# Prologue: decay row loaded and transposed on its own, ahead of the ln_w and b1 rows

A Trainium2 kernel in raw Bass, reviewed for correctness before it was run.

## The reference

~~~python
import numpy as np
import jax
import jax.numpy as jnp
def _softmax(x, axis=-1):
    return jax.nn.softmax(x, axis=axis)
def _gelu(x):
    return jax.nn.gelu(x, approximate=True)
def _silu(x):
    return jax.nn.silu(x)
def _sigmoid(x):
    return jax.nn.sigmoid(x)
def _layernorm(x, axis=-1, eps=1e-05):
    m = jnp.mean(x, axis=axis, keepdims=True)
    v = jnp.var(x, axis=axis, keepdims=True)
    return (x - m) / jnp.sqrt(v + eps)
def _scatter_add(tgt, idx, src, axis=0):
    return tgt.at[idx].add(src)
def _segment_sum(src, seg, n):
    return jax.ops.segment_sum(src, seg, n)
kernel_name = 'mk_seq_postln_d1_jaxref_r4_cb6094'
def setup_inputs(seed: int=0):
    np.random.seed(seed)
    _w = jnp.asarray
    def _L0_attn_setup():
        import jax, jax.numpy as jnp
        import numpy as np
        B, T, D = (4, 1024, 256)
        def _rmsnorm(y, w):
            return y * jax.lax.rsqrt(jnp.mean(y * y, axis=-1, keepdims=True) + 1e-06) * w
        key = jax.random.key(seed)
        ks = jax.random.split(key, 6)
        std = np.sqrt(2.0 / D).astype(np.float32)
        return {'x': jax.random.normal(ks[0], (B, T, D), dtype=jnp.float32), 'Wr': jax.random.normal(ks[1], (D, D), dtype=jnp.float32) * std, 'Wk': jax.random.normal(ks[2], (D, D), dtype=jnp.float32) * std, 'Wv': jax.random.normal(ks[3], (D, D), dtype=jnp.float32) * std, 'Wo': jax.random.normal(ks[4], (D, D), dtype=jnp.float32) * std, 'decay': jnp.ones((D,), dtype=jnp.float32) * 0.99, 'ln_w': jnp.ones((D,), dtype=jnp.float32)}
    _L0_attn_in = _L0_attn_setup()
    def _L0_ffn_setup():
        import jax, jax.numpy as jnp
        import numpy as np
        def _binarize(w):
            alpha = jax.lax.stop_gradient(jnp.mean(jnp.abs(w), axis=1, keepdims=True))
            bw = alpha * jnp.sign(w)
            return w + jax.lax.stop_gradient(bw - w)
        key = jax.random.key(seed)
        k1, k2, k3, k4, k5 = jax.random.split(key, 5)
        D, H = (256, 1024)
        x = jax.random.normal(k1, (64, 196, D), dtype=jnp.float32)
        w1 = jax.random.normal(k2, (H, D), dtype=jnp.float32) * 0.02
        b1 = jax.random.normal(k3, (H,), dtype=jnp.float32) * 0.02
        w2 = jax.random.normal(k4, (D, H), dtype=jnp.float32) * 0.02
        b2 = jax.random.normal(k5, (D,), dtype=jnp.float32) * 0.02
        return {'x': x, 'w1': w1, 'b1': b1, 'w2': w2, 'b2': b2}
    _L0_ffn_in = _L0_ffn_setup()
    _d = {'L0_attn_x': _L0_attn_in['x'], 'L0_attn_Wr': _L0_attn_in['Wr'], 'L0_attn_Wk': _L0_attn_in['Wk'], 'L0_attn_Wv': _L0_attn_in['Wv'], 'L0_attn_Wo': _L0_attn_in['Wo'], 'L0_attn_decay': _L0_attn_in['decay'], 'L0_attn_ln_w': _L0_attn_in['ln_w'], 'L0_ffn_w1': _L0_ffn_in['w1'], 'L0_ffn_b1': _L0_ffn_in['b1'], 'L0_ffn_w2': _L0_ffn_in['w2'], 'L0_ffn_b2': _L0_ffn_in['b2']}
    _x0 = _d['L0_attn_x']
    _d['L0_attn_x'] = jax.random.normal(jax.random.fold_in(jax.random.key(seed), 1), (8, 2048, 256), dtype=_x0.dtype)
    del _x0
    return _d
def reference(L0_attn_x, L0_attn_Wr, L0_attn_Wk, L0_attn_Wv, L0_attn_Wo, L0_attn_decay, L0_attn_ln_w, L0_ffn_w1, L0_ffn_b1, L0_ffn_w2, L0_ffn_b2):
    def _L0_attn_ref(x, Wr, Wk, Wv, Wo, decay, ln_w):
        import jax, jax.numpy as jnp
        import numpy as np
        B, T, D = (4, 1024, 256)
        def _rmsnorm(y, w):
            return y * jax.lax.rsqrt(jnp.mean(y * y, axis=-1, keepdims=True) + 1e-06) * w
        Bsz, Tlen, Dm = x.shape
        r = jax.nn.sigmoid(jnp.einsum('btd,ed->bte', x, Wr))
        k = jnp.einsum('btd,ed->bte', x, Wk)
        v = jnp.einsum('btd,ed->bte', x, Wv)
        dec = jax.nn.sigmoid(decay)
        log_decay = jnp.log(jnp.clip(dec, 1e-07))
        t = jnp.arange(Tlen, dtype=x.dtype)[:, None]
        scale = jnp.exp(t * log_decay[None, :])
        kv = k * v
        cum = jnp.cumsum(kv / jnp.clip(scale, 1e-10)[None], axis=1)
        state = cum * scale[None]
        y = _rmsnorm(r * state, ln_w)
        return jnp.einsum('btd,ed->bte', y, Wo)
    def _L0_ffn_ref(x, w1, b1, w2, b2):
        import jax, jax.numpy as jnp
        import numpy as np
        def _binarize(w):
            alpha = jax.lax.stop_gradient(jnp.mean(jnp.abs(w), axis=1, keepdims=True))
            bw = alpha * jnp.sign(w)
            return w + jax.lax.stop_gradient(bw - w)
        bw1 = _binarize(w1)
        h = jnp.einsum('bsd,hd->bsh', x, bw1) + b1
        h = jax.nn.gelu(h, approximate=False)
        bw2 = _binarize(w2)
        out = jnp.einsum('bsh,dh->bsd', h, bw2) + b2
        return out
    x = L0_attn_x
    x = _layernorm(x + _L0_attn_ref(x, L0_attn_Wr, L0_attn_Wk, L0_attn_Wv, L0_attn_Wo, L0_attn_decay, L0_attn_ln_w), axis=-1)
    x = _layernorm(x + _L0_ffn_ref(x, L0_ffn_w1, L0_ffn_b1, L0_ffn_w2, L0_ffn_b2), axis=-1)
    return x
_drawn_inputs = setup_inputs
def setup_inputs(seed=0):
    import zlib
    import numpy as np
    out = dict(_drawn_inputs(seed))
    spreads = {'L0_attn_decay': (0.9900000095367432, 0.2), 'L0_attn_ln_w': (1.0, 0.2)}
    factors = {'L0_ffn_b1': 8.0, 'L0_ffn_b2': 2.923}
    for name, (base, spread) in spreads.items():
        noise = np.random.default_rng([zlib.crc32(name.encode()), seed]).standard_normal(out[name].shape)
        drawn = base * np.exp(spread * noise) if base else spread * noise
        out[name] = jnp.asarray(drawn.astype(out[name].dtype))
    for name, factor in factors.items():
        out[name] = (out[name] * factor).astype(out[name].dtype)
    return out
~~~

## The kernel before

This version passed the check below.

Parts that the change does not touch are left out, as marked.

~~~python
import concourse.bass as bass
from concourse import mybir
from contextlib import ExitStack
P = 128
def postln_layer_kernel(nc, x, Wr, Wk, Wv, Wo, decay, ln_w, w1, b1, w2, b2, out):
    fp32, fp16, bf16 = mybir.dt.float32, mybir.dt.float16, mybir.dt.bfloat16
    ALU, ACT, AX = mybir.AluOpType, mybir.ActivationFunctionType, mybir.AxisListType
    B, T, D = x.shape
    H = w1.shape[0]
    CH = 512
    CPB = T // CH
    NCH = B * CPB
    TT = CH // P
    DC = D // P
    HC = H // P
    TOP = 16384.0
    X1S = 2048.0
    YTOP = 32768.0
    HTOP = 32768.0
    TINY_ROOT = 1e-15
    TINY = 1e-30
    EPS_RMS, EPS_LN = 1e-6, 1e-5
    CLIP_SCALE, LOG_CLIP = 1e-10, 23.025850929940457
    CLIP_DEC = 1e-7
# ... lines 25 to 27 left out
    with ctx:
        def sb(name, shape, dt=fp32):
            return ctx.enter_context(nc.sbuf_tensor(name, shape, dt))
        def sem(name):
            return ctx.enter_context(nc.semaphore(name))
        ident = sb("ident", [P, P])
        ones_col = sb("ones_col", [P, 1])
        quarters = sb("quarters", [P, TT])
# ... lines 36 to 46 left out
        alpha2_row = sb("alpha2_row", [P, TT // 2, D])
        diag = sb("diag", [P, DC, P])
        fold = sb("fold", [P, TT, P // TT])
        quarter = sb("quarter", [P, TT, TT])
        y_part = sb("y_part", [P, TT, TT])
        ms_all = sb("ms_all", [P, TT, TT])
        x_sq = sb("x_sq", [P, TT, D], bf16)
        hid_scale = sb("hid_scale", [P, 1])
        decay_f = sb("decay_f", [P, DC, CH])
        clip_g = sb("clip_g", [P, DC, T])
        w_inv = sb("w_inv", [P, 3])
        proj_in = sb("proj_in", [P, 3, DC, D])
        wo_in = sb("wo_in", [P, DC, D])
        w1_in = sb("w1_in", [P, HC, D])
        w2_in = sb("w2_in", [P, DC, H])
        w1_sgn = sb("w1_sgn", [P, HC, D], fp16)
        w2_sgn = sb("w2_sgn", [P, DC, H], fp16)
        steps = sb("steps", [P, T])
        rows = sb("rows", [2 * DC + HC, P])
        rows_c = sb("rows_c", [P, 2 * DC + HC])
        lnw_c = rows_c[:, DC:2 * DC]
        b1c = rows_c[:, 2 * DC:2 * DC + HC]
        dec_c = sb("dec_c", [P, 2, DC])
        log_clip = sb("log_clip", [P, 1])
        w_max = sb("w_max", [P, 6])
        w_scl = sb("w_scl", [P, 6])
        lnw_scl = sb("lnw_scl", [P, DC])
        alpha1 = sb("alpha1", [P, HC])
        alpha2 = sb("alpha2", [P, DC])
        hid_bound = sb("hid_bound", [P, 2, HC])
        x_in = [sb(f"x_in{n}", [P, TT, D]) for n in range(CPB)]
        x_scl = sb("x_scl", [P, CPB, 5])
        x_root = sb("x_root", [P, 1])
        x_st = sb("x_st", [P, 2, TT, D], fp16)
        x_t = sb("x_t", [P, 2, TT, DC, P], fp16)
        x_hi, x_lo = x_t[:, 0], x_t[:, 1]
        r_tanh = sb("r_tanh", [P, DC, CH])
# ... lines 84 to 123 left out
        z_t = w1_in[:, 0:TT, :]
        y_second = x1_st[:, :, :, :].rearrange("p s tt d -> p (s tt d)").bitcast(fp32).rearrange(
            "p (c t) -> p c t", c=DC)
        ps_o = ctx.enter_context(nc.psum_tensor("ps_o", [P, 2, CH], fp32))
        ps_f = ctx.enter_context(nc.psum_tensor("ps_f", [P, 2, CH], fp32))
        ps_r = ctx.enter_context(nc.psum_tensor("ps_r", [P, 3, CH], fp32))
        ps_s = ctx.enter_context(nc.psum_tensor("ps_s", [P, CH], fp32))
        f1_bank = [ps_f[:, 0, :], ps_f[:, 1, :], ps_r[:, 2, :]]
        NF = len(f1_bank)
        proj_bank = [ps_o[:, 0, :], ps_o[:, 1, :], ps_f[:, 0, :]]
        o_tok = ps_o[:, :, :].rearrange("p a (b d) -> p (a b) d", d=D)
        z_bank = [t[:, n, 0:D] for t in (ps_o, ps_r) for n in range(2)]
        o_last = ps_r[:, 0:2, :].rearrange("p a (b d) -> p (a b) d", d=D)
        x_bank, x_split = [ps_r[:, 1:3, :], ps_o, ps_f], [(x_hi, x_lo), (x1_hi, x1_lo), (x_hi, x_lo)]
        ps_sums = ps_s[:, 0:TT * TT]
        ps_bounds = ps_s[:, TT * TT:TT * TT + DC + 1]
        bounds_16 = bounds[:, :].bitcast(bf16)[:, 1::2]
        ps_wmax = ps_s[:, TT * TT + DC + 1:TT * TT + DC + 7]
        ps_rows = ps_s[:, P // 2:P // 2 + 2 * DC + HC]
        ps_womax = ps_f[:, 0, 0:2]
        ps_arow = ps_s[:, CH - D:CH]
        w_max_16 = w_max[:, :].bitcast(bf16)[:, 1::2]
        s_proj_in = [sem(f"proj_in_s{n}") for n in range(3)]
        s_wo_in, s_w1_in, s_w2_in = (sem(n) for n in ("wo_in_s", "w1_in_s", "w2_in_s"))
        s_rows_in, s_rows_t, s_rows, s_b2_in = (sem(n) for n in ("rows_in_s", "rows_t_s", "rows_s", "b2_in_s"))
        s_zeroed, s_ident, s_const = sem("zeroed_s"), sem("ident_s"), sem("const_s")
        s_wmax, s_wsum = sem("wmax_s"), sem("wsum_s")
        s_setup_pe, s_setup_ev, s_setup_v, s_setup_a = (sem(n) for n in ("setup_pe", "setup_ev", "setup_v", "setup_a"))
        s_sgn, s_sgn2, s_ready = sem("sgn_s"), sem("sgn2_s"), sem("weights_ready_s")
        s_w1T, s_w2T = sem("w1T_s"), sem("w2T_s")
        s_winv, s_wscl, s_proj_hi, s_alpha = sem("winv_s"), sem("wscl_s"), sem("proj_hi_s"), sem("alpha_s")
        s_clip, s_exp, s_clip_pool = sem("clip_s"), sem("exp_s"), sem("clip_pool_s")
        s_alpha2 = sem("alpha2_s")
        s_lnw, s_wo_hi = sem("lnw_s"), sem("wo_hi_s")
        s_passed = [sem("passed_pool_s"), sem("passed_dve_s")]
        s_x_in = [sem(f"x_in_s{n}") for n in range(CPB)]
        s_xscl, s_xun = sem("xscl_s"), sem("xun_s")
        s_xtmp = sem("xtmp_s")
        s_tx, s_xh, s_xl, s_xt = sem("tx_s"), sem("xh_s"), sem("xl_s"), sem("xt_s")
        s_proj, s_r, s_kg, s_kvg = sem("proj_s"), sem("r_s"), sem("kg_s"), sem("kvg_s")
        s_scan, s_y, s_ysq, s_ysqs = sem("scan_s"), sem("y_s"), sem("ysq_s"), sem("ysqs_s")
        s_yq, s_yq2, s_yscl, s_yinv2, s_yh, s_yl = (sem(n) for n in (
            "yq_s", "yq2_s", "yscl_s", "yinv2_s", "yh_s", "yl_s"))
        s_bounds, s_xbounds = sem("bounds_s"), sem("xbounds_s")
# ... lines 168 to 190 left out
                    step(b * CPB + j, b, j, NCH)
            for j in range(CPB):
                step((B - 1) * CPB + j, B - 1, j, CPB - j)
        def flat(t):
            return t.rearrange("p tt dc t -> p tt (dc t)")
        def banks(t):
            return t.rearrange("p a (b d) -> p (a b) d", d=D)
        def tile_groups(left):
            n = HC // 2 if left > 2 else 1
            return [slice(h, h + n) for h in range(0, HC, n)]
        POOL_TILES = [[2, 3], [1, 3, 5, 6]]
        ACT_TILES = [[h for h in range(HC) if h not in tiles] for tiles in POOL_TILES]
        pairs = [slice(h, h + 2) for h in range(0, HC, 2)]
        block = ctx.enter_context(nc.Block())
        @block.sync
        def _(sp):
            def load(c, b, j):
                sp.dma_start(x_in[j][:, :, :], x_v[c]).then_inc(s_x_in[j], 16)
            for row, w in ((0, decay), (DC, ln_w), (2 * DC, b1)):
                n = HC if row == 2 * DC else DC
                sp.dma_start(rows[row:row + n, :], w.rearrange("(c p) -> c p", p=P)).then_inc(s_rows_in, 16)
            load(0, 0, 0)
            for n, w in enumerate((Wk, Wv, Wr)):
                sp.dma_start(proj_in[:, n], w.rearrange("(c p) d -> p c d", p=P)).then_inc(s_proj_in[n], 16)
            load(1, 0, 1)
            sp.dma_start(wo_in[:, :, :], Wo.rearrange("(c p) d -> p c d", p=P)).then_inc(s_wo_in, 16)
            sp.dma_start(w1_in[:, :, :], w1.rearrange("(c p) d -> p c d", p=P)).then_inc(s_w1_in, 16)
            sp.dma_start(w2_in[:, :, :], w2.rearrange("(c p) h -> p c h", p=P)).then_inc(s_w2_in, 16)
            load(2, 0, 2)
            for n in range(CPB):
                sp.sem_inc(s_stored[n], 16)
            sp.sem_inc(s_zout, TT)
            sp.sem_inc(s_xt, 16)
            sp.sem_inc(s_x1t, 16)
            sp.sem_inc(s_zadd, 1)
            sp.dma_start(b2_row[:, :, :], b2.rearrange("(o n d) -> o n d", o=1, n=1).to_broadcast(
                [P, TT, D])).then_inc(s_b2_in, 16)
            load(3, 0, 3)
            sp.wait_ge(s_sgn, 1)
            sp.dma_start(w1T[:, :, :, :].rearrange("p hc dc t -> p (hc dc) t"),
                         w1_sgn[:, :, :].rearrange("p hc d -> p (hc d)"), transpose=True).then_inc(s_w1T, 16)
            sp.wait_ge(s_sgn2, 1)
            sp.dma_start(w2T[:, :, :, :].rearrange("p dc hc t -> p (dc hc) t"),
                         w2_sgn[:, :, :].rearrange("p dc h -> p (dc h)"), transpose=True).then_inc(s_w2T, 16)
            def transpose(dst, src):
                return sp.dma_start(dst[:, :, :, :, :].rearrange("p s tt dc t -> p (s tt dc) t"),
                                    src[:, :, :, :].rearrange("p s tt d -> p (s tt d)"), transpose=True)
            def step(i, b, j, left):
                if left > 4:
                    sp.wait_ge(s_u, TT * i + TT)
                    load(i + 4, b + 1, j)
                if left > 2:
                    sp.wait_ge(s_x1l, i + 2)
                    sp.wait_ge(s_f1, HC * i + HC)
                    sp.sem_inc(s_issued, 1)
                    transpose(x1_t, x1_st).then_inc(s_x1t, 16)
                if left > 3:
                    sp.wait_ge(s_xl, i + 4)
                    sp.wait_ge(s_proj, 6 * i + 18)
                    sp.sem_inc(s_issued, 1)
                    transpose(x_t, x_st).then_inc(s_xt, 16)
                if left == 1:
                    for part in (slice(0, 2), slice(2, 3), slice(3, TT)):
                        if part.stop <= TT // 2:
                            sp.wait_ge(s_zout, TT * i + TT + part.stop)
                        else:
                            sp.wait_ge(s_zlast, part.stop - TT // 2)
                        sp.dma_start(out_v[i][:, part], res[j][:, part, :]).then_inc(s_stored[j], 16)
            steps_of(sp, lambda: None, step)
            for n in range(CPB):
                sp.wait_ge(s_stored[n], 16 + 16 * B + (32 if n == CPB - 1 else 0))
        @block.tensor
        def _(pe):
            def transposes(dst, src, c, tts=range(TT)):
                for tt in tts:
                    for dc in range(DC):
                        last = nc.tensor.transpose(banks(dst)[:, tt, dc * P:(dc + 1) * P],
                                                   src[:, tt, dc * P:(dc + 1) * P], ident[:, :])
                return last
            def TX(c, b, j, first=False, slot=0):
# ... lines 271 to 275 left out
            def R(c, first, looped=True, ecs=range(DC), slot=0, ms=range(3)):
# ... lines 277 to 281 left out
                for ec in ecs:
                    for m in ms:
# ... lines 284 to 296 left out
                        for w, xx in ((proj_hi, x_split[slot][0]), (proj_hi, x_split[slot][1]),
# ... lines 298 to 302 left out
                            for dc in range(DC):
                                last = nc.tensor.matmul(ps_r[:, m, :], w[:, m, dc, ec * P:(ec + 1) * P],
                                                        xx[:, :, dc, :], start=(n == 0), stop=(n == 3 * DC - 1))
                                n += 1
                        last.then_inc(s_proj, 1)
            def sum_rows(c):
                pe.wait_ge(s_ypart, c + 1)
                nc.tensor.matmul(ps_sums, fold[:, :, :].rearrange("p q t -> p (q t)"),
                                 y_part[:, :, :].rearrange("p tt q -> p (tt q)"), start=True,
                                 stop=True).then_inc(s_sums, 1)
            def O(c, k, last_chunk=False):
                dst = o_last if last_chunk else o_tok
                pe.wait_ge(s_yq, c + 1)
                if k == 0:
# ... lines 317 to 322 left out
                def high(tt):
                    for dc in range(DC):
                        for n, w in enumerate((wo_hi, wo_lo)):
                            nc.tensor.matmul(dst[:, tt, :], y_hi[:, dc, tt * P:(tt + 1) * P], w[:, dc, :],
                                             start=(dc == 0 and n == 0), stop=False)
                def low(tt):
                    for dc in range(DC):
                        last = nc.tensor.matmul(dst[:, tt, :], y_lo[:, dc, tt * P:(tt + 1) * P], wo_hi[:, dc, :],
                                                start=False, stop=(dc == DC - 1))
                    return last
# ... lines 333 to 343 left out
            def T1(c, j, first):
                if not first:
                    pe.wait_ge(s_gelu, HC * c)
                for tt in range(TT):
                    pe.wait_ge(s_x1, TT * c + tt + 1)
                    last = transposes(ps_f[:, :, :], res[j], c, (tt,))
                last.then_inc(s_t1, 1)
            def F1(c, left, tiles=range(HC), moved=False, gates=2, sums_of=None):
# ... lines 352 to 355 left out
                for hc in tiles:
# ... lines 357 to 366 left out
                    for dc in range(DC):
                        for n, xx in enumerate((x1_hi, x1_lo)):
                            last = nc.tensor.matmul(f1_bank[hc % NF], w1T[:, hc, dc, :],
                                                    xx[:, :, dc, :], start=(dc == 0 and n == 0),
                                                    stop=(dc == DC - 1 and n == 1))
# ... lines 372 to 375 left out
            def idle_products(bank, n):
                for _ in range(n):
                    nc.tensor.transpose(bank[:, 0:P], ident[:, :], ident[:, :])
            def sum_xbound(c):
                pe.wait_ge(s_xsq, c + 1)
                nc.tensor.matmul(ps_bounds[:, DC:DC + 1], ones_16[:, :], bounds_16[:, DC:DC + 1], start=True,
                                 stop=True).then_inc(s_xbounds, 1)
            def sum_bounds(c, left):
# ... lines 384 to 388 left out
                if left > 3:
                    pe.wait_ge(s_xtmp, c + 2)
                nc.tensor.matmul(ps_bounds[:, 0:n], ones_16[:, :], bounds_16[:, 0:n], start=True,
                                 stop=True).then_inc(s_bounds, 1)
            def sum_wmax(dst, m, n, maxima):
                pe.wait_ge(s_wmax, maxima)
                nc.tensor.matmul(dst, ones_16[:, :], w_max_16[:, m:m + n], start=True,
                                 stop=True).then_inc(s_wsum, 1)
            def F2(c, left, pieces):
                if 0 in pieces[0][0] and pieces[0][1].start == 0:
                    if left > 2:
                        pe.wait_ge(s_u, TT * c + 2 * TT)
                    else:
                        pe.wait_ge(s_zmul, 2 * c)
                for tiles, hcs in pieces:
                    for hc in hcs:
                        if tiles[0] == 0:
                            pe.wait_ge(s_hl, HC * c + hc + 1)
                        for tt in tiles:
                            for n, hh in enumerate((hid_hi, hid_lo)):
                                last = nc.tensor.matmul(o_tok[:, tt, :], hh[:, hc, tt * P:(tt + 1) * P],
                                                        w2T[:, :, hc, :], start=(hc == 0 and n == 0),
                                                        stop=(hc == HC - 1 and n == 1))
                    if tiles[-1] % 2:
                        last.then_inc(s_f2, 1)
            def F2_last(c):
                pe.wait_ge(s_zmul, 2 * c)
                def products(tt, hcs):
                    for hc in hcs:
                        pe.wait_ge(s_hl, HC * c + hc + 1)
                        for n, hh in enumerate((hid_hi, hid_lo)):
                            last = nc.tensor.matmul(z_bank[tt], hh[:, hc, tt * P:(tt + 1) * P], w2T[:, :, hc, :],
                                                    start=(hc == 0 and n == 0), stop=(hc == HC - 1 and n == 1))
                        if hc == HC - 1:
# ... lines 423 to 434 left out
            def alpha2_to_row():
                pe.wait_ge(s_diag, 1)
                for dc in range(DC):
                    last = nc.tensor.matmul(ps_arow[:, dc * P:(dc + 1) * P], ones_sq[:, :], diag[:, dc, :],
                                            start=True, stop=True)
                last.then_inc(s_arow, 1)
            def proj_transposes(n):
                pe.wait_ge(s_proj_in[n], 16)
                for dc in range(DC):
                    for ec in range(DC):
                        last = nc.tensor.transpose(proj_bank[n][:, dc * D + ec * P:dc * D + (ec + 1) * P],
                                                   proj_in[:, n, ec, dc * P:(dc + 1) * P], ident[:, :])
                last.then_inc(s_setup_pe, 1)
            def wo_transposes():
                pe.wait_ge(s_wo_in, 16)
                for dc in range(DC):
                    for ec in range(DC):
                        last = nc.tensor.transpose(ps_f[:, 1, dc * D + ec * P:dc * D + (ec + 1) * P],
                                                   wo_in[:, ec, dc * P:(dc + 1) * P], ident[:, :])
                last.then_inc(s_setup_pe, 1)
            def prologue():
                n = 2 * DC + HC
                pe.wait_ge(s_ident, 1)
                idle_products(ps_f[:, 1, :], 5)
                pe.wait_ge(s_rows_in, 48)
                nc.tensor.transpose(ps_rows, rows[:, :], ident[0:n, 0:n]).then_inc(s_rows_t, 1)
                idle_products(ps_f[:, 1, :], 10)
                pe.wait_ge(s_x_in[0], 16)
                transposes(x_bank[0][:, 0:DC, :], x_in[0], 0, (0, 1, 2))
                sum_xbound(0)
                transposes(x_bank[0][:, 0:DC, :], x_in[0], 0, (3,)).then_inc(s_tx, 1)
                proj_transposes(0)
                pe.wait_ge(s_xtmp, 1)
                sum_wmax(ps_wmax[:, 0:1], 0, 1, 1)
                proj_transposes(1)
                pe.wait_ge(s_wscl, 1)
                sum_wmax(ps_wmax[:, 1:2], 1, 1, 2)
                proj_transposes(2)
                idle_products(ps_f[:, 1, :], TT)
                R(0, True, looped=False, ecs=(0,), ms=(0,))
                pe.wait_ge(s_wscl, 2)
                sum_wmax(ps_wmax[:, 2:3], 2, 1, 3)
                R(0, True, looped=False, ecs=(0,), ms=(1,))
                R(0, True, looped=False, ecs=(0,), ms=(2,))
                pe.wait_ge(s_wscl, 3)
                sum_xbound(1)
                wo_transposes()
                TX(1, 0, 1, True, slot=1)
                sum_wmax(ps_womax, 3, 2, 5)
                R(0, True, looped=False, ecs=(1,))
                R(1, False, looped=False, ecs=(0,), slot=1)
                sum_bounds(0, NCH)
                pe.wait_ge(s_setup_v, 2)
                TX(2, 0, 2, True, slot=2)
                R(1, False, looped=False, ecs=(1,), slot=1)
                O(0, 0)
                R(2, False, looped=False, ecs=(0,), slot=2)
                idle_products(ps_f[:, 1, :], 6)
                R(2, False, looped=False, ecs=(1,), slot=2, ms=range(2))
                T1(0, 0, True)
# ... lines 495 to 503 left out
                pe.wait_ge(s_ms, 2)
                idle_products(ps_s, 8)
                pe.wait_ge(s_xtmp, 4)
                alpha2_to_row()
                pe.wait_ge(s_w2T, 16)
            def step(i, b, j, left):
# ... lines 510 to 512 left out
                elif left > 1:
                    F2(i, left, [((0, 2), range(0, HC))] + odd[:1])
                    T1(i + 1, (j + 1) % CPB, False)
                    F2(i, left, odd[1:])
                else:
                    F2_last(i)
                if left > 1:
                    F1(i + 1, left - 1, range(0, 2), left > 2)
                if left > 2:
                    pe.wait_ge(s_ms, i + 2)
                    sum_bounds(i + 2, left)
                    F1(i + 1, left - 1, range(2, 3), True)
                    mid = HC - 2 if left > 3 else HC // 2 + 1
                    F1(i + 1, left - 1, range(3, mid - 1), True)
                    F1(i + 1, left - 1, range(mid - 1, mid), True, sums_of=i + 2)
# ... lines 528 to 535 left out
        def _(act):
# ... lines 537 to 564 left out
            def x1h(c, nth):
                act.wait_ge(s_t1, nth)
                nc.scalar.activation(flat(x1_hi), banks(ps_f[:, :, :]), ACT.Copy, scale=X1S).then_inc(s_x1h, 1)
            def gelu(c, tiles=range(HC)):
                for hc in tiles:
# ... lines 570 to 573 left out
            def xsq(c, b, j, looped=False):
                act.wait_ge(s_x_in[j], 16 * b + 16)
                if looped:
                    act.wait_ge(s_xbounds, 2)
                    act.wait_ge(s_bounds, c - 2)
                else:
                    act.wait_ge(s_xbounds, c)
                nc.scalar.activation(x_sq[:, :, :], x_in[j][:, :, :], ACT.Square,
# ... lines 582 to 592 left out
            def norm2(c, j, last=False):
                act.wait_ge(s_zshift, c + 1)
                for tt in range(TT // 2 if last else TT):
                    nc.scalar.activation(res[j][:, tt, :], res[j][:, tt, :], ACT.Identity,
                                         bias=z_shift[:, tt:tt + 1], scale=z_rstd[:, tt:tt + 1]).then_inc(s_zout, 1)
            def hh(c, part):
                act.wait_ge(s_gelu, HC * c + part.stop)
                nc.scalar.activation(hid_hi[:, part, :], hid[:, part, :], ACT.Copy,
                                     scale=hid_scale[:, :]).then_inc(s_hh, part.stop - part.start)
            act.wait_ge(s_rows, 1)
            nc.scalar.activation(dec_c[:, 0, :], rows_c[:, 0:DC], ACT.Sigmoid).then_inc(s_setup_a, 1)
            act.wait_ge(s_setup_v, 1)
            nc.scalar.activation(dec_c[:, 1, :], dec_c[:, 0, :], ACT.Ln).then_inc(s_setup_a, 1)
# ... lines 606 to 612 left out
            def clip_table(n):
                if n == 0:
                    act.wait_ge(s_clip, DC)
                else:
                    act.wait_ge(s_clip_pool, DC * n)
                for dc in range(DC):
                    part = clip_g[:, dc, n * CH:(n + 1) * CH]
                    nc.scalar.activation(part, part, ACT.Exp, bias=log_clip[:, :]).then_inc(s_exp, 1)
            def wo_split_hi():
                act.wait_ge(s_setup_pe, 4)
                act.wait_ge(s_lnw, 1)
                for dc in range(DC):
                    nc.scalar.activation(wo_hi[:, dc, :], ps_f[:, 1, dc * D:(dc + 1) * D], ACT.Copy,
                                         scale=lnw_scl[:, dc:dc + 1]).then_inc(s_wo_hi, 1)
            def signs(src, dst, landed, done_s):
# ... lines 628 to 734 left out
        def _(dve):
# ... lines 736 to 766 left out
            def scan_state(c, j, ec):
                dve.wait_ge(s_kvg, DC * c + ec + 1)
                first = state[(j + 1) % 2][:, ec, CH - 1:CH] if j % CPB else 0.0
                nc.vector.tensor_tensor_scan(state[j % 2][:, ec, :], decay_f[:, ec, :], kvg[:, ec, :], first,
                                             ALU.mult, ALU.add).then_inc(s_scan, 1)
# ... lines 772 to 829 left out
            def x1l(c):
                dve.wait_ge(s_x1h, c + 1)
                nc.vector.scalar_tensor_tensor(out=flat(x1_lo), in0=banks(ps_f[:, :, :]), scalar=X1S,
                                               in1=flat(x1_hi), op0=ALU.mult,
                                               op1=ALU.subtract).then_inc(s_x1l, 1)
            def hl(c, part, tail=None, first=False):
                if first:
                    dve.wait_ge(s_hh, part.stop)
                elif tail is None:
                    dve.wait_ge(s_hh, HC * c + (HC // 2 if part.stop <= HC // 2 else HC))
                elif part.start in POOL_TILES[tail]:
                    dve.wait_ge(s_hh_odd,  len(POOL_TILES[0]) * tail + POOL_TILES[tail].index(part.start) + 1)
                else:
                    dve.wait_ge(s_hh, HC * (NCH - 2) + len(ACT_TILES[0]) * tail +
                                ACT_TILES[tail].index(part.start) + 1)
# ... lines 845 to 894 left out
                done[0] += 1
                ins.then_inc(chain, 1)
                dve.wait_ge(chain, done[0])
            def proj_maximum(n):
                dve.wait_ge(s_proj_in[n], 16)
                nc.vector.tensor_reduce(w_max[:, n:n + 1], proj_in[:, n], AX.XY, ALU.max,
                                        apply_absolute_value=True).then_inc(s_wmax, 1)
            def proj_scale(n):
                dve.wait_ge(s_wsum, n + 1)
                link(nc.vector.tensor_scalar(w_inv[:, n:n + 1], ps_wmax[:, n:n + 1], TINY, 1.0 / TOP, ALU.max, ALU.mult))
                nc.vector.reciprocal(w_scl[:, n:n + 1], w_inv[:, n:n + 1]).then_inc(s_wscl, 1)
            def proj_split_lo(n):
                dve.wait_ge(s_proj_hi, n + 1)
                nc.vector.scalar_tensor_tensor(out=proj_lo[:, n].rearrange("p c e -> p (c e)"), in0=proj_bank[n],
                                               scalar=w_scl[:, n:n + 1],
                                               in1=proj_hi[:, n].rearrange("p c e -> p (c e)"), op0=ALU.mult,
                                               op1=ALU.subtract).then_inc(s_setup_ev, 1)
            dve.wait_ge(s_rows_t, 1)
            nc.vector.tensor_copy(rows_c[:, :], ps_rows).then_inc(s_rows, 1)
            dve.wait_ge(s_setup_a, 1)
            nc.vector.tensor_scalar_max(dec_c[:, 0, :], dec_c[:, 0, :], CLIP_DEC).then_inc(s_setup_v, 1)
            dve.wait_ge(s_ident, 1)
            nc.vector.tensor_reduce(quarters[:, :], ident[:, :].rearrange("p (q t) -> p q t", q=TT), AX.X,
                                    ALU.add).then_inc(s_fold, 1)
            dve.wait_ge(s_fold, 1)
            nc.vector.tensor_scalar(quarter[:, :, :], quarters[:, :].rearrange("p (o q) -> p o q", o=1).to_broadcast(
                [P, TT, TT]), 1.0 / D, None, ALU.mult)
            nc.vector.tensor_reduce(fold[:, 0, :], ident[:, :].rearrange("p (q t) -> p t q", q=TT), AX.X,
                                    ALU.add).then_inc(s_fold, 1)
            def clip_logs(n):
                dve.wait_ge(s_const, 1)
                dve.wait_ge(s_setup_a, 2)
                part = slice(n * CH, (n + 1) * CH)
                for dc in range(DC):
                    nc.vector.tensor_scalar(clip_g[:, dc, part], steps[:, part], dec_c[:, 1, dc:dc + 1], -LOG_CLIP,
                                            ALU.mult, ALU.min).then_inc(s_clip, 1)
            dve.wait_ge(s_x_in[0], 16)
            nc.vector.scalar_tensor_tensor(out=x_sq[:, :, :], in0=x_in[0][:, :, :], scalar=1.0, in1=x_in[0][:, :, :],
                                           op0=ALU.mult, op1=ALU.mult,
                                           accum_out=bounds[:, DC:DC + 1]).then_inc(s_xsq, 1)
            proj_maximum(0)
            take_xbound(0, 0)
            clip_logs(0)
            proj_scale(0)
            proj_maximum(1)
            xl(0, 0)
            proj_scale(1)
            proj_split_lo(0)
            proj_maximum(2)
            proj_split_lo(1)
            proj_scale(2)
            dve.wait_ge(s_wscl, 3)
            nc.vector.tensor_scalar_mul(w_inv[:, 2:3], w_inv[:, 2:3], 0.5).then_inc(s_winv, 1)
            def wo_maxima():
                dve.wait_ge(s_wo_in, 16)
                dve.wait_ge(s_rows, 1)
                nc.vector.tensor_reduce(w_max[:, 3:4], wo_in[:, :, :], AX.XY, ALU.max,
                                        apply_absolute_value=True).then_inc(s_wmax, 1)
                nc.vector.tensor_reduce(w_max[:, 4:5], lnw_c[:, :], AX.X, ALU.max,
                                        apply_absolute_value=True).then_inc(s_wmax, 1)
            wo_maxima()
            proj_split_lo(2)
            def wo_scale():
                dve.wait_ge(s_wsum, 4)
                link(nc.vector.tensor_scalar_max(w_max[:, 3:5], ps_womax, TINY_ROOT))
                link(nc.vector.tensor_scalar(w_max[:, 3:4], w_max[:, 3:4], w_max[:, 4:5], 1.0 / TOP, ALU.mult,
                                             ALU.mult))
                nc.vector.tensor_copy(wo_inv[:, :], w_max[:, 3:4])
                link(nc.vector.reciprocal(w_scl[:, 3:4], w_max[:, 3:4]))
                nc.vector.tensor_scalar(lnw_scl[:, :], lnw_c[:, :], w_scl[:, 3:4], None, ALU.mult).then_inc(s_lnw, 1)
            def wo_split_lo():
                dve.wait_ge(s_wo_hi, DC)
                for dc in range(DC):
                    last = nc.vector.scalar_tensor_tensor(out=wo_lo[:, dc, :], in0=ps_f[:, 1, dc * D:(dc + 1) * D],
                                                          scalar=lnw_scl[:, dc:dc + 1], in1=wo_hi[:, dc, :],
                                                          op0=ALU.mult, op1=ALU.subtract)
                last.then_inc(s_setup_v, 1)
            def hidden_bound():
                dve.wait_ge(s_alpha, HC)
                dve.wait_ge(s_rows, 1)
                link(nc.vector.scalar_tensor_tensor(out=hid_bound[:, 0, :], in0=b1c[:, :], scalar=-1.0,
                                                    in1=b1c[:, :], op0=ALU.mult, op1=ALU.max))
                link(nc.vector.tensor_tensor(hid_bound[:, 1, :], hid_bound[:, 0, :], alpha1[:, :], ALU.add))
                nc.vector.tensor_reduce(w_max[:, 5:6], hid_bound[:, 1, :], AX.X, ALU.max).then_inc(s_wmax, 1)
                nc.vector.tensor_scalar_mul(f1_scale[:, :], alpha1[:, :], 1.0 / (D * X1S)).then_inc(s_ready, 1)
            def hidden_scale():
                dve.wait_ge(s_wsum, 5)
                nc.vector.tensor_scalar_max(w_max[:, 5:6], ps_wmax[:, 5:6], TINY).then_inc(s_hread, 1)
                dve.wait_ge(s_hread, 1)
                link(nc.vector.reciprocal(w_scl[:, 5:6], w_max[:, 5:6]))
                nc.vector.tensor_scalar_mul(hid_scale[:, :], w_scl[:, 5:6], HTOP).then_inc(s_ready, 1)
            def prologue():
                dve.wait_ge(s_exp, DC)
                kvs(0, 0, 0, between=lambda: take_xbound(1, 1))
                scans(0, 0, 0)
                xl(1, 1, slot=1)
                kvs(0, 0, 1)
                wo_scale()
# ... lines 993 to 1029 left out
            def first_part(i, b, j, left):
                parts = tile_groups(left)
                if left == 2:
                    for part in parts[:2]:
                        hl(i, part, 0)
                residual1(i + 1, (j + 1) % CPB, o_tok if left > 2 else o_last)
                if left > 2:
                    ustats(i + 1)
# ... lines 1038 to 1043 left out
                    scans(i + 2, (j + 2) % CPB, 1)
                else:
                    ustats(i + 1)
                    for part in parts[2:]:
# ... lines 1048 to 1050 left out
            def step(i, b, j, left):
# ... lines 1052 to 1055 left out
                if left > 2:
                    take_bounds(i + 2, j if left > 4 else None)
                if left > 1:
                    zmul(i, (1,))
# ... lines 1060 to 1078 left out
        def _(pool):
# ... lines 1080 to 1103 left out
            def diagonal():
# ... lines 1105 to 1109 left out
                for dc in range(DC):
                    last = nc.gpsimd.tensor_scalar(diag[:, dc, :], ident[:, :], alpha2[:, dc:dc + 1], 1.0, ALU.mult,
                                                   ALU.mult)
                last.then_inc(s_diag, 1)
# ... lines 1114 to 1146 left out
            def root_z_half(c, half):
# ... lines 1148 to 1155 left out
                if half == 0:
# ... lines 1157 to 1160 left out
                    nc.gpsimd.tensor_tensor(z_shift[:, cols], z_neg[:, cols], z_rstd[:, cols],
                                            ALU.mult).then_inc(s_zshift, 1)
            nc.gpsimd.memset(ident[:, :], 0.0).then_inc(s_zeroed, 1)
            nc.gpsimd.memset(ones_col[:, :], 1.0)
            nc.gpsimd.memset(ones_sq[:, :], 1.0)
# ... lines 1166 to 1170 left out
            pool.wait_ge(s_zeroed, 1)
            nc.gpsimd.affine_select(out=ident[:, :], in_=ident[:, :], compare_op=ALU.not_equal, fill=1.0, base=0,
                                    pattern=[[-1, P]], channel_multiplier=1).then_inc(s_ident, 1)
            nc.gpsimd.memset(log_clip[:, :], LOG_CLIP)
# ... lines 1175 to 1243 left out
_INS = ['L0_attn_x', 'L0_attn_Wr', 'L0_attn_Wk', 'L0_attn_Wv', 'L0_attn_Wo', 'L0_attn_decay', 'L0_attn_ln_w',
        'L0_ffn_w1', 'L0_ffn_b1', 'L0_ffn_w2', 'L0_ffn_b2']
_OUTS = [((8, 2048, 256), 'float32')]
def kernel(**inputs):
# ... lines 1248 to 1253 left out
    for name in _INS:
        a = _np.ascontiguousarray(inputs[name])
        arrays[f"in_{name}_dram"] = a
        args.append(nc.dram_tensor(f"in_{name}_dram", a.shape, _mybir.dt.from_np(a.dtype), kind="ExternalInput").ap())
    for i, (shape, dtype) in enumerate(_OUTS):
        dt = _mybir.dt.from_np(_np.dtype(dtype))
        args.append(nc.dram_tensor(f"out_{i}_dram", shape, dt, kind="ExternalOutput").ap())
# ... lines 1261 to 1265 left out
~~~

## The change

The prologue packed decay, ln_w and b1 into one row tile and transposed it only after all three loads had landed. This version gives decay its own tile, semaphore and PSUM columns, so the sigmoid, log and clip-table chain can start after one small DMA and the first x chunk is issued right behind it. The ln_w and b1 rows load after x and are transposed into a free bank once the x transposes are issued. They reach `rows_c` before the weight bounds need them.

~~~diff
--- before.py
+++ after.py
@@ -61,9 +61,10 @@
         w2_in = sb("w2_in", [P, DC, H])
         w1_sgn = sb("w1_sgn", [P, HC, D], fp16)
         w2_sgn = sb("w2_sgn", [P, DC, H], fp16)
         steps = sb("steps", [P, T])
-        rows = sb("rows", [2 * DC + HC, P])
+        decay_rows = sb("decay_rows", [DC, P])
+        rows = sb("rows", [DC + HC, P])
         rows_c = sb("rows_c", [P, 2 * DC + HC])
         lnw_c = rows_c[:, DC:2 * DC]
         b1c = rows_c[:, 2 * DC:2 * DC + HC]
         dec_c = sb("dec_c", [P, 2, DC])
@@ -138,15 +139,17 @@
         ps_sums = ps_s[:, 0:TT * TT]
         ps_bounds = ps_s[:, TT * TT:TT * TT + DC + 1]
         bounds_16 = bounds[:, :].bitcast(bf16)[:, 1::2]
         ps_wmax = ps_s[:, TT * TT + DC + 1:TT * TT + DC + 7]
-        ps_rows = ps_s[:, P // 2:P // 2 + 2 * DC + HC]
+        ps_decay = ps_s[:, P // 2:P // 2 + DC]
+        ps_rows = ps_f[:, 0, 0:DC + HC]
         ps_womax = ps_f[:, 0, 0:2]
         ps_arow = ps_s[:, CH - D:CH]
         w_max_16 = w_max[:, :].bitcast(bf16)[:, 1::2]
         s_proj_in = [sem(f"proj_in_s{n}") for n in range(3)]
         s_wo_in, s_w1_in, s_w2_in = (sem(n) for n in ("wo_in_s", "w1_in_s", "w2_in_s"))
         s_rows_in, s_rows_t, s_rows, s_b2_in = (sem(n) for n in ("rows_in_s", "rows_t_s", "rows_s", "b2_in_s"))
+        s_decay_in = sem("decay_in_s")
         s_zeroed, s_ident, s_const = sem("zeroed_s"), sem("ident_s"), sem("const_s")
         s_wmax, s_wsum = sem("wmax_s"), sem("wsum_s")
         s_setup_pe, s_setup_ev, s_setup_v, s_setup_a = (sem(n) for n in ("setup_pe", "setup_ev", "setup_v", "setup_a"))
         s_sgn, s_sgn2, s_ready = sem("sgn_s"), sem("sgn2_s"), sem("weights_ready_s")
@@ -205,12 +208,12 @@
         @block.sync
         def _(sp):
             def load(c, b, j):
                 sp.dma_start(x_in[j][:, :, :], x_v[c]).then_inc(s_x_in[j], 16)
-            for row, w in ((0, decay), (DC, ln_w), (2 * DC, b1)):
-                n = HC if row == 2 * DC else DC
-                sp.dma_start(rows[row:row + n, :], w.rearrange("(c p) -> c p", p=P)).then_inc(s_rows_in, 16)
+            sp.dma_start(decay_rows[:, :], decay.rearrange("(c p) -> c p", p=P)).then_inc(s_decay_in, 16)
             load(0, 0, 0)
+            sp.dma_start(rows[0:DC, :], ln_w.rearrange("(c p) -> c p", p=P)).then_inc(s_rows_in, 16)
+            sp.dma_start(rows[DC:DC + HC, :], b1.rearrange("(c p) -> c p", p=P)).then_inc(s_rows_in, 16)
             for n, w in enumerate((Wk, Wv, Wr)):
                 sp.dma_start(proj_in[:, n], w.rearrange("(c p) d -> p c d", p=P)).then_inc(s_proj_in[n], 16)
             load(1, 0, 1)
             sp.dma_start(wo_in[:, :, :], Wo.rearrange("(c p) d -> p c d", p=P)).then_inc(s_wo_in, 16)
@@ -452,24 +455,27 @@
                         last = nc.tensor.transpose(ps_f[:, 1, dc * D + ec * P:dc * D + (ec + 1) * P],
                                                    wo_in[:, ec, dc * P:(dc + 1) * P], ident[:, :])
                 last.then_inc(s_setup_pe, 1)
             def prologue():
-                n = 2 * DC + HC
+                n = DC + HC
                 pe.wait_ge(s_ident, 1)
                 idle_products(ps_f[:, 1, :], 5)
-                pe.wait_ge(s_rows_in, 48)
-                nc.tensor.transpose(ps_rows, rows[:, :], ident[0:n, 0:n]).then_inc(s_rows_t, 1)
+                pe.wait_ge(s_decay_in, 16)
+                nc.tensor.transpose(ps_decay, decay_rows[:, :], ident[0:DC, 0:DC]).then_inc(s_rows_t, 1)
                 idle_products(ps_f[:, 1, :], 10)
                 pe.wait_ge(s_x_in[0], 16)
                 transposes(x_bank[0][:, 0:DC, :], x_in[0], 0, (0, 1, 2))
                 sum_xbound(0)
                 transposes(x_bank[0][:, 0:DC, :], x_in[0], 0, (3,)).then_inc(s_tx, 1)
+                pe.wait_ge(s_rows_in, 32)
+                nc.tensor.transpose(ps_rows, rows[:, :], ident[0:n, 0:n]).then_inc(s_rows_t, 1)
                 proj_transposes(0)
                 pe.wait_ge(s_xtmp, 1)
                 sum_wmax(ps_wmax[:, 0:1], 0, 1, 1)
                 proj_transposes(1)
                 pe.wait_ge(s_wscl, 1)
                 sum_wmax(ps_wmax[:, 1:2], 1, 1, 2)
+                pe.wait_ge(s_rows, 2)
                 proj_transposes(2)
                 idle_products(ps_f[:, 1, :], TT)
                 R(0, True, looped=False, ecs=(0,), ms=(0,))
                 pe.wait_ge(s_wscl, 2)
@@ -909,9 +915,9 @@
                                                scalar=w_scl[:, n:n + 1],
                                                in1=proj_hi[:, n].rearrange("p c e -> p (c e)"), op0=ALU.mult,
                                                op1=ALU.subtract).then_inc(s_setup_ev, 1)
             dve.wait_ge(s_rows_t, 1)
-            nc.vector.tensor_copy(rows_c[:, :], ps_rows).then_inc(s_rows, 1)
+            nc.vector.tensor_copy(rows_c[:, 0:DC], ps_decay).then_inc(s_rows, 1)
             dve.wait_ge(s_setup_a, 1)
             nc.vector.tensor_scalar_max(dec_c[:, 0, :], dec_c[:, 0, :], CLIP_DEC).then_inc(s_setup_v, 1)
             dve.wait_ge(s_ident, 1)
             nc.vector.tensor_reduce(quarters[:, :], ident[:, :].rearrange("p (q t) -> p q t", q=TT), AX.X,
@@ -934,8 +940,10 @@
                                            accum_out=bounds[:, DC:DC + 1]).then_inc(s_xsq, 1)
             proj_maximum(0)
             take_xbound(0, 0)
             clip_logs(0)
+            dve.wait_ge(s_rows_t, 2)
+            nc.vector.tensor_copy(rows_c[:, DC:2 * DC + HC], ps_rows).then_inc(s_rows, 1)
             proj_scale(0)
             proj_maximum(1)
             xl(0, 0)
             proj_scale(1)
@@ -946,9 +954,9 @@
             dve.wait_ge(s_wscl, 3)
             nc.vector.tensor_scalar_mul(w_inv[:, 2:3], w_inv[:, 2:3], 0.5).then_inc(s_winv, 1)
             def wo_maxima():
                 dve.wait_ge(s_wo_in, 16)
-                dve.wait_ge(s_rows, 1)
+                dve.wait_ge(s_rows, 2)
                 nc.vector.tensor_reduce(w_max[:, 3:4], wo_in[:, :, :], AX.XY, ALU.max,
                                         apply_absolute_value=True).then_inc(s_wmax, 1)
                 nc.vector.tensor_reduce(w_max[:, 4:5], lnw_c[:, :], AX.X, ALU.max,
                                         apply_absolute_value=True).then_inc(s_wmax, 1)
@@ -970,9 +978,9 @@
                                                           op0=ALU.mult, op1=ALU.subtract)
                 last.then_inc(s_setup_v, 1)
             def hidden_bound():
                 dve.wait_ge(s_alpha, HC)
-                dve.wait_ge(s_rows, 1)
+                dve.wait_ge(s_rows, 2)
                 link(nc.vector.scalar_tensor_tensor(out=hid_bound[:, 0, :], in0=b1c[:, :], scalar=-1.0,
                                                     in1=b1c[:, :], op0=ALU.mult, op1=ALU.max))
                 link(nc.vector.tensor_tensor(hid_bound[:, 1, :], hid_bound[:, 0, :], alpha1[:, :], ALU.add))
                 nc.vector.tensor_reduce(w_max[:, 5:6], hid_bound[:, 1, :], AX.X, ALU.max).then_inc(s_wmax, 1)
~~~

## The check

The check is the build for the chip, then a run in the instruction-level simulator with its race detector on. The run must end, and the outputs must be finite and agree with the reference within bounds. The ways it can end:

A. it passes
B. a data race: two accesses to the same memory (SBUF, PSUM or DRAM) that nothing orders, a PSUM bank conflict among them
C. a semaphore race: a wait that different increments can meet, or an increment or clear that is not ordered with a wait and can change what the wait sees
D. deadlock or hang: instructions wait on each other for ever, whether the build finds the cycle, the simulator stops, or the run times out
E. NaN or inf turns up in an output or on the way
F. wrong values: finite, but they differ from the reference by more than the check allows
G. a read of memory that was never written or still holds another tile's data, or an access out of bounds
H. the build refuses the kernel: no space, an operand or instruction that the hardware rules do not allow, or a check of the builder such as low-precision accumulation
I. the chip stops the program with an error

## The review, before the run

Constants: DC=2, HC=8, TT=4. `rows` therefore has 10 partitions, `decay_rows` has 2 and `rows_c` has 12 columns.

**PSUM bank `ps_f[:, 0, :]` (the new place for `ps_rows`).** This deserves the least trust, because `proj_bank[2]` and `ps_womax` are the same bank.
- PE writes columns 0 to 9 and increments `s_rows_t` to 2. DVE reads them after `dve.wait_ge(s_rows_t, 2)`.
- The next writer of the bank is `proj_transposes(2)`. It stands behind the added `pe.wait_ge(s_rows, 2)`, which the copy itself increments.
- Between the two, PE writes only `ps_o` (`proj_transposes(0)` and `(1)`) and `ps_s` (`sum_wmax`). The idle products before and after use `ps_f[:, 1, :]`, another bank.
- ACT has no reason to read this bank before `proj_transposes(2)`. No collision is found.
- `ps_womax` is written much later, behind the third projection, as before.

**PSUM bank `ps_s` (`ps_decay`, columns 64 and 65).** The next PE write is `sum_xbound(0)`, which waits for `s_xsq`. DVE issues that square only after `dve.wait_ge(s_setup_a, 1)`. ACT gives that increment only after `act.wait_ge(s_rows, 1)`, so the copy has finished. The chain is the old one.

**Written bits.** The new transposes are single writes. No accumulation group is open in either bank when they run.

**Semaphore counts.**
- `s_decay_in`: one DMA, 16, wait 16.
- `s_rows_in`: two DMAs, 32, wait 32, so no partial count is used.
- `s_rows_t`: two ordered PE increments, waits 1 and 2.
- `s_rows`: two ordered DVE increments. ACT waits 1, which covers only `rows_c[:, 0:DC]`. `wo_maxima`, `hidden_bound` and PE wait 2.

**Deadlock.** DVE now stops at `s_rows_t` 2 between `clip_logs(0)` and `proj_scale(0)`.
- PE reaches the second transpose after `s_x_in[0]`, `s_xsq` 1 and `s_rows_in` 32. DVE supplies the square earlier, and the loads wait on nothing.
- `take_xbound(0, 0)` needs `sum_xbound(0)`, which PE issues before the second transpose.
- `clip_logs(0)` needs ACT's Ln, which needs only the first copy and `s_setup_v` 1.
- PE's wait for `s_rows` 2 follows its wait for `s_wscl` 1. `proj_scale(0)` gives that after the copy, so the new PE wait cannot close a cycle.

**Layout.** `rows[0:DC]` holds ln_w and `rows[DC:DC+HC]` holds b1. The copy writes `rows_c[:, DC:2 * DC + HC]`, 10 columns from 10. So `lnw_c` is columns 2:4 and `b1c` is 4:12, unchanged. The transposes are [2,128] to [128,2] and [10,128] to [128,10], with identities of matching size.

**Uninitialised reads.** Both row tiles are written in full by DMA before they are transposed. The two copies together fill all 12 columns of `rows_c`.

**Readers of the late columns.**
- `lnw_c` feeds `wo_maxima` directly, and `wo_scale` after it on the same engine.
- `b1c` feeds `hidden_bound`, which waits for 2 and then increments `s_ready`. The GELU bias presumably follows that; its lines are not shown. An unseen reader that waits only for `s_rows` 1, and that nothing else orders after the second copy, would be a race.

**Two copies into `rows_c`.** They touch disjoint columns. ACT's Sigmoid has finished reading columns 0:2 before the second copy, through `s_setup_a` 1.

**Space.** `decay_rows` adds 512 bytes per partition. The Trainium skill's SBUF page gives about 208 KiB usable. The visible tiles are near 95 KiB, and a guess at the hidden ones brings the total near 200 KiB. Aliases such as `z_t = w1_in[:, 0:TT, :]` suggest that space is watched, so a refusal is possible but not likely. One more semaphore should fit.

**Numerics.** The same values are transposed by an exact identity product. No scale or bound changes.

Chances: A 87%, B 4%, C 1%, D 2%, E 0.5%, F 1%, G 1%, H 3%, I 0.5%.

Forecast: A

## The result

The version passed the check. It also gave the right result on a Trainium2 chip.

## An earlier try

An earlier version of this change failed with a semaphore race:

~~~text
SemaphoreRace: PE (I-236) waits for semaphore $106 rows_in_s >= 16, which can be met by SP (I-52) (incremented it to 16) and also by SP (I-55) (incremented it to 48): on hardware the wait may pass after either.
~~~

From that version to this one:

~~~diff
--- before.py
+++ after.py
@@ -142,18 +142,19 @@
         ps_wmax = ps_s[:, TT * TT + DC + 1:TT * TT + DC + 7]
         ps_decay = ps_s[:, P // 2:P // 2 + DC]
         ps_rows = ps_f[:, 0, 0:DC + HC]
         ps_womax = ps_f[:, 0, 0:2]
         ps_arow = ps_s[:, CH - D:CH]
         w_max_16 = w_max[:, :].bitcast(bf16)[:, 1::2]
         s_proj_in = [sem(f"proj_in_s{n}") for n in range(3)]
         s_wo_in, s_w1_in, s_w2_in = (sem(n) for n in ("wo_in_s", "w1_in_s", "w2_in_s"))
         s_rows_in, s_rows_t, s_rows, s_b2_in = (sem(n) for n in ("rows_in_s", "rows_t_s", "rows_s", "b2_in_s"))
+        s_decay_in = sem("decay_in_s")
         s_zeroed, s_ident, s_const = sem("zeroed_s"), sem("ident_s"), sem("const_s")
         s_wmax, s_wsum = sem("wmax_s"), sem("wsum_s")
         s_setup_pe, s_setup_ev, s_setup_v, s_setup_a = (sem(n) for n in ("setup_pe", "setup_ev", "setup_v", "setup_a"))
         s_sgn, s_sgn2, s_ready = sem("sgn_s"), sem("sgn2_s"), sem("weights_ready_s")
         s_w1T, s_w2T = sem("w1T_s"), sem("w2T_s")
         s_winv, s_wscl, s_proj_hi, s_alpha = sem("winv_s"), sem("wscl_s"), sem("proj_hi_s"), sem("alpha_s")
         s_clip, s_exp, s_clip_pool = sem("clip_s"), sem("exp_s"), sem("clip_pool_s")
         s_alpha2 = sem("alpha2_s")
         s_lnw, s_wo_hi = sem("lnw_s"), sem("wo_hi_s")
@@ -202,19 +203,19 @@
             return [slice(h, h + n) for h in range(0, HC, n)]
         POOL_TILES = [[2, 3], [1, 3, 5, 6]]
         ACT_TILES = [[h for h in range(HC) if h not in tiles] for tiles in POOL_TILES]
         pairs = [slice(h, h + 2) for h in range(0, HC, 2)]
         block = ctx.enter_context(nc.Block())
         @block.sync
         def _(sp):
             def load(c, b, j):
                 sp.dma_start(x_in[j][:, :, :], x_v[c]).then_inc(s_x_in[j], 16)
-            sp.dma_start(decay_rows[:, :], decay.rearrange("(c p) -> c p", p=P)).then_inc(s_rows_in, 16)
+            sp.dma_start(decay_rows[:, :], decay.rearrange("(c p) -> c p", p=P)).then_inc(s_decay_in, 16)
             load(0, 0, 0)
             sp.dma_start(rows[0:DC, :], ln_w.rearrange("(c p) -> c p", p=P)).then_inc(s_rows_in, 16)
             sp.dma_start(rows[DC:DC + HC, :], b1.rearrange("(c p) -> c p", p=P)).then_inc(s_rows_in, 16)
             for n, w in enumerate((Wk, Wv, Wr)):
                 sp.dma_start(proj_in[:, n], w.rearrange("(c p) d -> p c d", p=P)).then_inc(s_proj_in[n], 16)
             load(1, 0, 1)
             sp.dma_start(wo_in[:, :, :], Wo.rearrange("(c p) d -> p c d", p=P)).then_inc(s_wo_in, 16)
             sp.dma_start(w1_in[:, :, :], w1.rearrange("(c p) d -> p c d", p=P)).then_inc(s_w1_in, 16)
             sp.dma_start(w2_in[:, :, :], w2.rearrange("(c p) h -> p c h", p=P)).then_inc(s_w2_in, 16)
@@ -452,26 +453,26 @@
                 for dc in range(DC):
                     for ec in range(DC):
                         last = nc.tensor.transpose(ps_f[:, 1, dc * D + ec * P:dc * D + (ec + 1) * P],
                                                    wo_in[:, ec, dc * P:(dc + 1) * P], ident[:, :])
                 last.then_inc(s_setup_pe, 1)
             def prologue():
                 n = DC + HC
                 pe.wait_ge(s_ident, 1)
                 idle_products(ps_f[:, 1, :], 5)
-                pe.wait_ge(s_rows_in, 16)
+                pe.wait_ge(s_decay_in, 16)
                 nc.tensor.transpose(ps_decay, decay_rows[:, :], ident[0:DC, 0:DC]).then_inc(s_rows_t, 1)
                 idle_products(ps_f[:, 1, :], 10)
                 pe.wait_ge(s_x_in[0], 16)
                 transposes(x_bank[0][:, 0:DC, :], x_in[0], 0, (0, 1, 2))
                 sum_xbound(0)
                 transposes(x_bank[0][:, 0:DC, :], x_in[0], 0, (3,)).then_inc(s_tx, 1)
-                pe.wait_ge(s_rows_in, 48)
+                pe.wait_ge(s_rows_in, 32)
                 nc.tensor.transpose(ps_rows, rows[:, :], ident[0:n, 0:n]).then_inc(s_rows_t, 1)
                 proj_transposes(0)
                 pe.wait_ge(s_xtmp, 1)
                 sum_wmax(ps_wmax[:, 0:1], 0, 1, 1)
                 proj_transposes(1)
                 pe.wait_ge(s_wscl, 1)
                 sum_wmax(ps_wmax[:, 1:2], 1, 1, 2)
                 pe.wait_ge(s_rows, 2)
                 proj_transposes(2)
~~~

## Which parts matter

Each of these was run through the same check:

- the change without its part at lines 209 to 460 (from `for row, w in ((0, decay), (DC, ln_w), (2 * DC, b1)):`) of the kernel before: was refused by the build ("IndexError: slice (Some(4), Some(12), None) for dimension 0 is out of range [0, 10] for [10, 128] /   line 1269, in kernel: postln_layer_kernel(nc, *args) /   line 208, in postln_layer_kernel: @block.sync")
- the change without its part at lines 913 to 938 (from `nc.vector.tensor_copy(rows_c[:, :], ps_rows).then_inc(s_rows, 1)`) of the kernel before: was refused by the build ("AssertionError: tensor_copy free size mismatch: AP[0] has 12 elements per partition, AP[1] has 10 elements per partition /   line 1267, in kernel: postln_layer_kernel(nc, *args) /   line 740, in postln_layer_kernel: @block.vector")
- the change without its part at lines 950 to 974 (from `dve.wait_ge(s_rows, 1)`) of the kernel before: passed the check

## Why

The change splits one transpose into two, so every count on the old path had to be checked again. It holds because each new wait names a total that only the intended work can reach.

**Row loads.** Decay counts on its own semaphore: `.then_inc(s_decay_in, 16)` against `pe.wait_ge(s_decay_in, 16)`. The two later loads share `s_rows_in`, and PE waits for 32, their whole sum.

The earlier try decides this point. It put decay on `s_rows_in` as well and had PE wait for 16, then for 48. The detector refused the first wait, since it "can be met by SP (I-52) (incremented it to 16) and also by SP (I-55) (incremented it to 48)". The Trainium skill's page on DMA gives the reason: loads from one issuing engine need not complete in order, and each raises its semaphore piecemeal. Increments from a later load could therefore fill 16 while `decay_rows` is still incomplete. The final total of 48 was never ambiguous.

**Two increments on `s_rows_t`.** The first transpose is followed in PE code by `sum_xbound(0)`, which waits for `s_xsq`. DVE raises `s_xsq` only after its own `dve.wait_ge(s_rows_t, 1)`. So the second transpose cannot be what meets the first wait.

**Two increments on `s_rows`.** ACT waits for 1 and then runs the Sigmoid that raises `s_setup_a`. DVE waits for `s_setup_a` 1 before it reaches the second copy. The Sigmoid is therefore never released by the wrong copy.

**`ps_rows` in `ps_f[:, 0, :]`.** PE writes it, DVE reads it after `dve.wait_ge(s_rows_t, 2)`, and `proj_transposes(2)` then overwrites the bank. `pe.wait_ge(s_rows, 2)` stands before that overwrite, and the copy itself raises the count. What happens without this one wait is not run: it stands after line 460 of the kernel before, outside the parts that were left out. PE's wait for `s_wscl` 1 stands just above it, and DVE issues `proj_scale(0)`, which raises that count, after the copy, so this wait may repeat an ordering that is already there.

**Readers of `lnw_c` and `b1c`.** The waits for 2 in `wo_maxima` and `hidden_bound` are not what orders them. With both set back to 1, the check still passed. The printed order explains it:
- PE passes `pe.wait_ge(s_rows, 2)` before `sum_wmax(ps_wmax[:, 2:3], 2, 1, 3)`, the third increment of `s_wsum`.
- DVE waits for that third increment in `proj_scale(2)`, before the call `wo_maxima()`.
- `hidden_bound` is defined after that call, so it is issued later still.

DVE has thus already learned, through PE, that the copy finished. The waits for 2 state the need plainly, but they are redundant here.

**No cycle.** In DVE code the new wait for `s_rows_t` 2 comes after the x square, `take_xbound(0, 0)` and `clip_logs(0)`. In PE code the second transpose comes after the x transposes and `sum_xbound(0)`. From DVE, those need only work placed before the new wait. PE's wait for `s_rows` 2 comes after its second transpose, so the copy needs nothing further from PE.

**Layout.** The copies fill columns 0 to 1 and 2 to 11 of `rows_c`, so `lnw_c` and `b1c` keep their places. The refusal "AP[0] has 12 elements per partition, AP[1] has 10 elements per partition" shows only that the old copy does not fit the new tiles. It says nothing about ordering.

The evidence does not show whether the new order is faster.

## On a chip

This version also gave the right result on a Trainium2 chip, so little is left open for these inputs. The hazard of the earlier try depends on timing: the Trainium skill's DMA page reports a chip reading stale data when two loads in flight shared one semaphore, so a clean chip run of that version would not have cleared it. No chip run of the earlier version is shown.

## The review in hindsight

The forecast was right. The step that decided it is the semaphore count: "`s_rows_in`: two DMAs, 32, wait 32, so no partial count is used", with decay alone on its own semaphore. That is exactly the point on which the earlier try failed.

The review also found the reused bank behind `proj_bank[2]`, named the wait placed before its overwrite, and placed the new waits in code order before ruling out a cycle.

One thing was left unsaid. It lists "`wo_maxima`, `hidden_bound` and PE wait 2" as if the three carried equal weight. The run without the first two passed, because PE's wait already reaches DVE through the third `s_wsum` increment and `proj_scale(2)`. This does not affect the forecast.

Its remaining doubts, an unseen reader behind `s_rows` 1 and the SBUF space, were fairly marked as lying in lines not shown. The build and the race detector closed both.

## What to carry to other kernels

When a load is taken out of a group to be used early, give it a semaphore of its own. On a semaphore that several DMAs in flight share, wait only for their full sum, since a lower value can include increments from a later load while an earlier one is still incomplete. When one copy becomes two, recount every wait on its semaphore, and follow the orderings through other engines to see which waits carry the ordering and which only repeat it.
